# A change to a kernel

A Trainium2 kernel in raw Bass. Each change is traced through the code before it is run; then its result is given, and at the end why.

## The inputs

From the reference program:

~~~python
kernel_name = 'mk_xattn_ffn_d1_seqx_r2_c568e7'
~~~

The reference program's inputs, by name, type and shape:

~~~text
x: float32 [8, 512, 512]
ctx_1024: float32 [8, 512, 512]
L0_xattn_Wq: float32 [512, 512]
L0_xattn_bq: float32 [512]
L0_xattn_Wk: float32 [512, 512]
L0_xattn_bk: float32 [512]
L0_xattn_Wv: float32 [512, 512]
L0_xattn_bv: float32 [512]
L0_xattn_Wo: float32 [512, 512]
L0_xattn_bo: float32 [512]
L0_ffn_w_gate: float32 [1536, 512]
L0_ffn_w_up: float32 [1536, 512]
L0_ffn_w_down: float32 [512, 1536]
~~~

## The kernel

This version passes the check below. Parts that the changes do not touch are left out, as marked.

~~~python
from contextlib import ExitStack
import concourse.bass as bass
import numpy as np
from concourse import mybir
from concourse.alu_op_type import AluOpType as ALU
F32, F16, BF16 = mybir.dt.float32, mybir.dt.float16, mybir.dt.bfloat16
I16, U16 = mybir.dt.int16, mybir.dt.uint16
ACT = mybir.ActivationFunctionType
AXX = mybir.AxisListType.X
P = 128
B, S, E = 8, 512, 512
H, D = 16, 32
I = 1536
C = E // P
ST = S // P
# ... lines 16 to 21 left out
X_UP = 16.0
W_UP = 256.0
QK_UP = 8.0
PROJ_DOWN = 1.0 / (X_UP * W_UP)
# ... lines 26 to 33 left out
class Count:
    def __init__(self, sem):
        self.sem, self.n, self.turn, self.growth = sem, 0, None, 0
    def value(self, back=0):
        assert self.turn is None or self.n > back
        return self.n - back if self.turn is None else self.turn * self.growth + (self.n - back)
    def up(self, k=1):
        self.n += k
        return self.value()
    def enter(self, turn, growth):
        self.turn, self.growth, self.entered = turn, growth, self.n
    def leave(self, turns):
        assert self.n - self.entered == self.growth, (self.sem, self.n - self.entered, self.growth)
        self.turn, self.n = None, self.n + (turns - 1) * self.growth
def wait(eng, count_or_sem, value=None, past=None):
    sem = count_or_sem.sem if isinstance(count_or_sem, Count) else count_or_sem
    if value is None:
        value = count_or_sem.value()
    if not isinstance(value, int) or value > 0:
        eng.wait_ge(sem, value)
        if past and not isinstance(value, int):
            eng.sem_inc(past, 1)
class Batch:
    def __init__(self, c, turn=None):
        self.c, self.turn, self.par = c, turn, c % 2
    def index(self):
        return self.c if self.turn is None else self.turn * 2 + self.c
    def step(self, k):
        return Batch(self.c + k, self.turn)
def weight_stage(nc, wf, attn_w, wf_parts, wa_parts):
    N = 3 * IC // 2
    NB = 2 * 512 // BLOCK
    with ExitStack() as ctx:
        def sb(n, s, d):
            return ctx.enter_context(nc.sbuf_tensor("w_" + n, s, d))
# ... lines 69 to 78 left out
        def sem(n):
            return ctx.enter_context(nc.semaphore("w_" + n))
# ... lines 81 to 84 left out
        s_hi = sem("hi")
        s_lo = sem("lo")
# ... lines 87 to 90 left out
        with nc.Block() as block:
# ... lines 92 to 178 left out
            def _(pe):
                pe.wait_ge(s_id, 2)
                def pair(k, n, first):
                    pe.wait_ge(s_q, n * 5 + 5)
                    if not first:
                        pe.wait_ge(s_lo, n - 1)
# ... lines 185 to 194 left out
def attention_stage(nc, x, ctxT, wa_parts, biases, rope, x1, xn2T, peak):
    with ExitStack() as ctx:
        def sb(n, s, d):
            return ctx.enter_context(nc.sbuf_tensor("a_" + n, s, d))
        def sem(n):
            return ctx.enter_context(nc.semaphore("a_" + n))
        W = {m: sb("W" + m, [P, 2, C, E], F16) for m in "qkvo"}
        b_q, b_k, b_v = (sb("b" + m, [P, C], F32) for m in "qkv")
        b_o = sb("bo", [P, E], F32)
        cos, sin = sb("cos", [P, S], F32), sb("sin", [P, S], F32)
        xt = sb("xt", [P, ST, E], F32)
# ... lines 206 to 212 stand in the diff
        rot = sb("rot", [P, 2, S], F32)
        qkp = sb("qkp", [P, 2, C, S], F16)
        qs = [sb(f"qs{k}", [P, C, HG, S], F16) for k in range(2)]
        ks = [sb(f"ks{k}", [P, C, HG, S], F16) for k in range(2)]
        v = sb("v", [P, ST, E], F32)
        pt = sb("pt", [P, 10, S], F32)
        rden, att = sb("rden", [P, S], F32), sb("att", [P, S], F32)
        aop = [sb(f"aop{k}", [P, 2, C, S], F16) for k in range(2)]
        mx = sb("mx", [P, ST, HG], F32)
# ... lines 222 to 233 left out
        proj = [ps(f"proj{k}") for k in range(2)]
        sc = [ps(f"sc{k}") for k in range(2)]
        sct = [ps(f"sct{k}") for k in range(2)]
        ps_o, ps_d = ps("o"), ps("d")
        s_const = sem("const")
        s_w = sem("w")
        s_dc = sem("dve_const")
        s_x, s_c = sem("x_in"), sem("c_in")
        s_ln = sem("ln_stats")
        s_rstd = sem("ln_rstd")
        s_xn = sem("xn")
        s_chi, s_clo = sem("c_hi"), sem("c_lo")
# ... lines 246 to 252 stand in the diff
        s_sfull, s_sread = sem("sc_full"), sem("sc_read")
        s_m = sem("m_parts")
        s_min = sem("m_placed")
        s_tfull, s_exp = sem("sct_full"), sem("exp")
        s_pv, s_pvread, s_norm = sem("pv"), sem("pv_read"), sem("norm")
        s_aohi, s_aolo = sem("ao_hi"), sem("ao_lo")
        s_res, s_resb = sem("resid_in"), sem("resid_bias")
        s_x1, s_ln2, s_rstd2, s_xn2, s_peak = sem("x1"), sem("ln2_stats"), sem("ln2_rstd"), sem("xn2"), sem("peak")
        s_x1out = [sem(f"x1_out{k}") for k in range(2)]
# ... lines 262 to 271 stand in the diff
            turn(Batch(0), False, True)
            turn(Batch(1), True, True)
            with eng.Fori(0, PAIRS_LOOPED) as i:
                for c in counts:
                    c.enter(i, growth[c.sem])
                turn(Batch(2, i), True, True)
                turn(Batch(3, i), True, True)
            for c in counts:
                c.leave(PAIRS_LOOPED)
            turn(Batch(6), True, True)
            turn(Batch(7), True, False)
            turn(Batch(8), True, False)
        def order(b, has_prev, has_next):
# ... lines 285 to 297 stand in the diff
        def heads_blocks(pair, transposed):
            a, z = 2 * pair, 2 * pair + 1
            if transposed:
                return [[(a, 0, 0)], [(a, 1, 0), (a, 3, 384)], [(z, 0, 0)], [(z, 1, 0), (z, 3, 384)],
                        [(a, 2, 0), (z, 2, 256)]]
# ... lines 303 to 309 left out
        s_past = {e: sem(f"past_{e}") for e in ("sp", "pool", "dve", "act")}
        with nc.Block() as block:
            @block.sync
            def _(sp):
                def sp_wait(*what):
                    wait(sp, *what, past=s_past["sp"])
# ... lines 316 to 320 left out
                sp.dma_start(cos[:], rope[0]).then_inc(s_w, 16)
                sp.dma_start(sin[:], rope[1]).then_inc(s_w, 16)
                full, sread, x1c, lo = (Count(s) for s in (s_full, s_sread, s_x1, s_lo))
                evac, clo = Count(s_evac), Count(s_clo)
                x1out, xn2out = [Count(s) for s in s_x1out], Count(s_xn2out)
                counts = [full, sread, x1c, lo, evac, clo, *x1out, xn2out]
                def turn(b, has_prev, has_next):
                    for kind, t, *arg in order(b, has_prev, has_next):
                        if kind == "load":
# ... lines 330 to 333 left out
                            sp.dma_start(xt[:], x[t.index()].rearrange("(s p) e -> p s e", p=P)).then_inc(s_x, 16)
                            sp_wait(clo)
                            sp.dma_start(ct[:], ctxT[t.index()].rearrange("(c p) t -> p c t", p=P)).then_inc(s_c, 16)
# ... lines 337 to 344 left out
                        elif kind == "k_end":
                            sp_wait(lo)
                            stack(sp, ks[t.par], qkp, ROLE_K, s_kst)
                        elif kind == "q_end":
                            sp_wait(lo)
                            stack(sp, qs[t.par], qkp, ROLE_Q, s_qst)
                        elif kind == "scores":
                            sread.up(10)
                        elif kind == "rows":
                            sp_wait(s_sread, sread.up())
                            for part in range(2):
                                sp.dma_start(qs[t.par][KROWS + part:KROWS + part + 1, arg[0], :, :],
                                             mrow[part * HG:(part + 1) * HG, :]).then_inc(s_min, 16)
                        elif kind == "out":
                            full.up(len(arg[0])), evac.up(len(arg[0]))
# ... lines 360 to 365 stand in the diff
                                sp_wait(s_x1, x1c.up())
# ... lines 367 to 378 stand in the diff
                sp_wait(xn2out)
            @block.gpsimd
            def _(pool):
                def pool_wait(*what):
                    wait(pool, *what, past=s_past["pool"])
# ... lines 384 to 392 left out
                    pool.affine_select(out=t[:], in_=t[:], compare_op=ALU.not_equal, fill=1.0, base=0,
                                       pattern=[[-1, P]], channel_multiplier=1).then_inc(s_const, 1)
                pool.affine_select(out=mask_s[:], in_=mask_s[:], compare_op=ALU.is_ge, fill=MASKED, base=0,
                                   pattern=[[-1, P]], channel_multiplier=1).then_inc(s_const, 1)
# ... lines 397 to 413 stand in the diff
                            pool_wait(s_ln, ln.up(8))
                            pool_wait(xn1)
                            pool.tensor_scalar(rstd[:], mv[:, :, 1], EPS, None, ALU.add).then_inc(s_rstd, 1)
                            pool_wait(s_rstd, rstdc.up())
# ... lines 418 to 451 stand in the diff
                                pool.tensor_scalar(rstd2[:, st:st + 1], mv2[:, st, 1:2], EPS, None,
                                                   ALU.add).then_inc(s_rstd2, 1)
                                pool_wait(s_rstd2, rstd2c.up())
                                pool.tensor_tensor(rstd2[:, st:st + 1], rstd2[:, st:st + 1], power[:, 0:1],
                                                   ALU.pow).then_inc(s_rstd2, 1)
                                rstd2c.up()
                run(pool, counts, turn)
# ... lines 459 to 469 stand in the diff
                            wait(act, s_c, c_in.up(16))
                            act.activation(cp[:, 0], ct[:], ACT.Copy, scale=X_UP).then_inc(s_chi, 1)
                            clo.up()
                        elif kind == "x":
# ... lines 474 to 479 stand in the diff
                            bias = b_k if kind == "k" else b_q
                            for eo in arg[0]:
                                wait(act, s_full, full.up())
                                wait(act, s_lo, lo.value(3))
# ... lines 484 to 493 stand in the diff
                                if u == 0:
# ... lines 495 to 505 stand in the diff
                                act.activation(sum1[st % 2], proj[st % 2][:], ACT.Copy,
                                               scale=PROJ_DOWN).then_inc(s_evac, 1)
                                x1out[st % 2].up(16)
                                xn2c.up()
# ... lines 510 to 543 stand in the diff
                    wait(dve, s_hi, hi.up())
                    dve.tensor_tensor(dst[:, 1, item % 4], tmp[:, item % 4], dst[:, 0, item % 4],
                                      ALU.subtract).then_inc(s_lo, 1)
                    lo.up()
                def norm_x1(st):
# ... lines 549 to 555 stand in the diff
                    pk.up()
                def turn(b, has_prev, has_next):
                    for kind, t, *arg in order(b, has_prev, has_next):
                        if kind == "norm_x":
                            wait(dve, s_x, x_in.up(16))
                            wait(dve, xn)
                            for st in range(ST):
                                dve.bn_stats(stats[:, st], xt[:, st]).then_inc(s_ln, 1)
                            for st in range(ST):
                                wait(dve, s_ln, ln.up(), past=s_past["dve"])
                                dve.bn_aggr(mv[:, st], stats[:, st]).then_inc(s_ln, 1)
                            ln.up(4)
                            wait(dve, s_rstd, rstdc.up(2))
                            for st in range(ST):
                                dve.tensor_scalar(xt[:, st], xt[:, st], mv[:, st, 0:1], rstd[:, st:st + 1],
                                                  ALU.subtract, ALU.mult).then_inc(s_xn, 1)
                            xn.up(4)
                        elif kind == "c_parts":
                            wait(dve, s_chi, chi.up())
                            dve.scalar_tensor_tensor(cp[:, 1], ct[:], X_UP, cp[:, 0], ALU.mult,
                                                     ALU.subtract).then_inc(s_clo, 1)
                        elif kind == "x":
                            for ec in range(C):
                                evac.up()
                                low(ec, xp)
                        elif kind in "kq":
                            for eo in arg[0]:
                                rotate(eo)
                                if eo > 0:
                                    rope_sum(eo - 1)
                                if eo > 1:
                                    low(eo - 2, qkp)
                        elif kind in ("k_end", "q_end"):
                            rope_sum(3)
                            low(2, qkp)
# ... lines 591 to 595 left out
                        elif kind == "scores":
                            wait(dve, mc)
                            for pair in range(2):
                                for blocks in heads_blocks(pair, False):
                                    wait(dve, s_sfull, sfull.up())
# ... lines 601 to 608 left out
                                    last.then_inc(s_sread, 1)
                                    sread.up()
                            wait(dve, sread)
                            dve.tensor_scalar(mp[:, :, 0], mx[:], -1.0 / M_DOWN, None, ALU.mult).then_inc(s_m, 1)
                            wait(dve, s_m, mc.up())
                            dve.scalar_tensor_tensor(mp[:, :, 1], mx[:], -1.0 / M_DOWN, mp[:, :, 0],
                                                     ALU.mult, ALU.subtract).then_inc(s_m, 1)
                            mc.up()
                        elif kind == "rows":
                            wait(dve, s_sfull, sfull.up())
                            wait(dve, minn)
                            bank = sc[(sfull.n - 1) % 2]
# ... lines 621 to 641 stand in the diff
                                wait(dve, s_evac, evac.up())
                                wait(dve, s_resb, resb.up())
                                dve.tensor_tensor(sum1[st % 2], sum1[st % 2], resid, ALU.add).then_inc(s_x1, 1)
                                wait(dve, s_x1, x1c.up())
                                wait(dve, xn2c)
                                dve.bn_stats(stats2[:, st], sum1[st % 2]).then_inc(s_ln2, 1)
# ... lines 648 to 655 stand in the diff
                run(dve, counts, turn)
                wait(dve, pk)
            @block.tensor
            def _(pe):
                evac, xn, lo, clo, kst, qst = (Count(s) for s in (s_evac, s_xn, s_lo, s_clo, s_kst, s_qst))
                sread, mc, minn, exp, pvr, aolo, xn2c = (Count(s) for s in (s_sread, s_m, s_min, s_exp, s_pvread, s_aolo, s_xn2))
# ... lines 662 to 668 stand in the diff
                    return proj[(evac.n - 1) % 2]
                def product(bank, left, right):
                    n = 0
                    for c in range(C):
                        for a, z in ((0, 0), (0, 1), (1, 0)):
                            last = pe.matmul(bank[:], left(a, c), right(z, c), start=n == 0, stop=n == 3 * C - 1)
                            n += 1
                    last.then_inc(s_full, 1)
                def turn(b, has_prev, has_next):
                    for kind, t, *arg in order(b, has_prev, has_next):
                        if kind == "x":
                            wait(pe, s_xn, xn.up(4))
# ... lines 681 to 686 left out
                        elif kind == "k":
                            if arg[0][0] == 0:
                                wait(pe, s_clo, clo.up())
# ... lines 690 to 730 left out
                        elif kind == "exp":
                            g = arg[0]
                            wait(pe, s_min, minn.up(32))
                            for pair in range(2):
                                for blocks in heads_blocks(pair, True):
                                    exp.up()
                                    wait(pe, s_exp, exp.value(2))
# ... lines 738 to 744 left out
                                    last.then_inc(s_tfull, 1)
                        elif kind == "pv":
                            g = arg[0]
                            wait(pe, exp)
                            wait(pe, pvr)
                            where = {}
                            for pair in range(2):
                                for u, blocks in enumerate(heads_blocks(pair, True)):
                                    for j, tb, col in blocks:
                                        where[j, tb] = (pair * 5 + u, col)
                            for tb in range(ST):
                                w = S - tb * P
                                for dst in (ps_o, ps_d):
                                    for j in range(HG):
                                        u, col = where[j, tb]
                                        head = (HG * g + j) * D
                                        left = v[:, tb, head:head + D] if dst is ps_o else ones[:]
# ... lines 762 to 773 stand in the diff
                        elif kind == "xn2":
                            wait(pe, s_xn2, xn2c.up(4))
                            for st in range(ST):
                                bank = next_bank()
                                for ec in range(C):
                                    last = pe.transpose(bank[:, ec * P:(ec + 1) * P], xt[:, st, ec * P:(ec + 1) * P], ident[:])
                                last.then_inc(s_full, 1)
                run(pe, counts, turn)
# ... lines 782 to 805 left out
class Scalars:
    def __init__(self, dve, table, sem):
        self.dve, self.table, self.sem, self.n = dve, table, sem, 0
    def col(self, k):
        return self.table[:, k:k + 1]
# ... lines 811 to 814 left out
    def quantisation(self, top, unit, scale, inverse):
        dve, col = self.dve, self.col
# ... lines 817 to 820 left out
        self.after(dve.tensor_scalar(col(TMP), col(top), col(unit), 1.0 / QMAX_A, ALU.mult, ALU.mult))
        self.after(dve.tensor_scalar(col(scale), col(TMP), TINY, None, ALU.max))
        self.after(dve.reciprocal(col(TMP), col(scale)))
        self.after(dve.tensor_tensor(col(inverse), col(TMP), col(unit), ALU.mult))
def gate_stage(nc, wf_parts, xn2T, x_int, g_raw, table, peak_x, peak_g):
    with ExitStack() as ctx:
        def sb(n, s, d):
            return ctx.enter_context(nc.sbuf_tensor("g_" + n, s, d))
# ... lines 829 to 835 stand in the diff
        top = sb("top", [P, 2 * CH], F32)
        bank = [ctx.enter_context(nc.psum_tensor(f"g_bank{k}", [P, S], F32)) for k in range(RING)]
        s_w, s_ready, s_max, s_sc = sem("w"), sem("ready"), sem("max"), sem("scalars")
        s_x = [sem(f"x{k}") for k in range(2)]
        s_xst = [sem(f"xst{k}") for k in range(2)]
        s_int, s_hi, s_lo = sem("int"), sem("hi"), sem("lo")
        s_full, s_evac, s_top, s_peak = sem("full"), sem("evac"), sem("top"), sem("peak")
# ... lines 843 to 845 left out
        s_past = {e: sem(f"past_{e}") for e in ("sp", "pool", "dve", "act")}
        with nc.Block() as block:
            @block.sync
            def _(sp):
                def sp_wait(*what):
                    wait(sp, *what, past=s_past["sp"])
                ints, lo, evac, full = Count(s_int), Count(s_lo), Count(s_evac), Count(s_full)
                def load(k, t):
                    sp_wait(s_int, ints.value(1))
                    ints.up()
                    sp.dma_start(xn[k][:], xn2T[t]).then_inc(s_x[k], 16)
# ... lines 857 to 880 left out
            def _(act):
                ints, full, xst, st, tops = (Count(s_int), Count(s_full), [Count(s) for s in s_xst],
                                             [Count(s) for s in s_st], Count(s_top))
                def turn(t, last):
                    for k in range(2):
# ... lines 886 to 889 left out
                        act.activation(xp[k][:, 0], xi[k][:], ACT.Copy).then_inc(s_hi, 1)
                        for c in range(CH):
                            wait(act, st[c % 2])
                            wait(act, s_top, tops.value(1))
                            st[c % 2].up(16)
                            tops.up()
                            for j in range(PIECES):
                                wait(act, s_full, full.up())
                                act.activation(stage[c % 2][:, j], bank[(c * PIECES + j) % RING][:],
                                               ACT.Copy).then_inc(s_evac, 1)
                tiles_in_pairs(act, [ints, full, *xst, *st, tops], growth, turn)
            @block.vector
            def _(dve):
                sc = Scalars(dve, table, s_sc)
                x, hi, ints, evac, tops, peak, lo = ([Count(s) for s in s_x], Count(s_hi), Count(s_int), Count(s_evac),
                                                     Count(s_top), Count(s_peak), Count(s_lo))
                sc.after(dve.memset(peak_g[:], 0.0))
                dve.tensor_reduce(sc.col(TOP), peak_x[:], AXX, ALU.max).then_inc(s_ready, 1)
                dve.wait_ge(s_max, 1)
                sc.quantisation(X_MAX, None, X_S, X_INV)
                sc.after(dve.tensor_scalar(sc.col(X_UNIT), sc.col(X_S), 1.0 / W_UP, None, ALU.mult))
                def turn(t, last):
                    wait(dve, peak)
# ... lines 913 to 919 stand in the diff
                        for c in range(CH):
                            wait(dve, s_evac, evac.up(PIECES))
                            n = k * CH + c
                            dve.tensor_reduce(top[:, n:n + 1], stage[c % 2][:].rearrange("p a n -> p (a n)"), AXX,
# ... lines 924 to 926 left out
                    dve.tensor_tensor(peak_g[:], peak_g[:], top[:], ALU.max).then_inc(s_peak, 1)
# ... lines 928 to 931 left out
            def _(pe):
                lo, evac = Count(s_lo), Count(s_evac)
                def turn(t, last):
                    for k in range(2):
                        wait(pe, s_lo, lo.up())
                        for ic in range(IC):
# ... lines 938 to 940 left out
                            wait(pe, s_evac, evac.value(RING))
                            three_pass_product(pe, bank[ic % RING][:], C, lambda a, c: w[:, ic, a, c],
                                               lambda z, c: xp[k][:, z, c]).then_inc(s_full, 1)
                tiles_in_pairs(pe, [lo, evac], growth, turn)
def up_stage(nc, wf_parts, x_int, g_raw, u_raw, table, peak_g, peak_u, peak_f, gq):
    with ExitStack() as ctx:
        def sb(n, s, d):
            return ctx.enter_context(nc.sbuf_tensor("u_" + n, s, d))
        def sem(n):
            return ctx.enter_context(nc.semaphore("u_" + n))
        w = sb("w", [P, IC, 2, C, P], F16)
        xp = [sb(f"xp{k}", [P, 2, C, S], F16) for k in range(2)]
# ... lines 953 to 962 left out
        s_full, s_evac, s_top, s_peak = sem("full"), sem("evac"), sem("top"), sem("peak")
# ... lines 964 to 967 left out
        s_past = {e: sem(f"past_{e}") for e in ("sp", "pool", "dve", "act")}
        with nc.Block() as block:
            @block.sync
            def _(sp):
                def sp_wait(*what):
                    wait(sp, *what, past=s_past["sp"])
# ... lines 974 to 976 left out
                full, evac, gqc = Count(s_full), Count(s_evac), Count(s_gq)
# ... lines 978 to 997 left out
            def _(act):
                full, tops, ftop, gqc = Count(s_full), Count(s_top), Count(s_ftop), Count(s_gq)
                st, g = [Count(s) for s in s_st], [Count(s) for s in s_g]
                act.wait_ge(s_set, 1)
                def turn(t, last):
                    for k in range(2):
                        for c in range(CH):
# ... lines 1005 to 1010 left out
                            act.activation(ints, raw[c % 2][:], ACT.Copy,
                                           scale=table[:, G_INV:G_INV + 1]).then_inc(s_gq, 1)
# ... lines 1013 to 1019 left out
                            act.activation(sig[c % 2][:], ints, ACT.Sigmoid,
                                           scale=table[:, G_S:G_S + 1]).then_inc(s_sig, 1)
                tiles_in_pairs(act, [full, tops, ftop, gqc, *st, *g], growth, turn)
            @block.vector
            def _(dve):
                sc = Scalars(dve, table, s_sc)
# ... lines 1026 to 1070 left out
def peak_stage(nc, u_raw, table, peak_u, peak_f, peak_o, gq):
    with ExitStack() as ctx:
        def sb(n, s, d):
            return ctx.enter_context(nc.sbuf_tensor("p_" + n, s, d))
        def sem(n):
            return ctx.enter_context(nc.semaphore("p_" + n))
# ... lines 1077 to 1084 left out
        s_sig, s_sigq, s_f, s_fq, s_uq, s_o, s_top, s_peak = (
# ... lines 1086 to 1088 left out
        s_past = {e: sem(f"past_{e}") for e in ("sp", "pool", "dve", "act")}
# ... lines 1090 to 1092 left out
                def sp_wait(*what):
                    wait(sp, *what, past=s_past["sp"])
# ... lines 1095 to 1166 left out
def down_stage(nc, wf_parts, u_raw, x1, out, table, peak_o, gq):
    with ExitStack() as ctx:
        def sb(n, s, d):
            return ctx.enter_context(nc.sbuf_tensor("d_" + n, s, d))
        def sem(n):
            return ctx.enter_context(nc.semaphore("d_" + n))
# ... lines 1173 to 1177 left out
        res = [sb(f"res{k}", [P, E], F32) for k in range(2)]
# ... lines 1179 to 1183 left out
        s_uq, s_oi, s_hi, s_lo, s_pass, s_full, s_y = (sem(n) for n in ("uq", "oi", "hi", "lo", "pass", "full", "y"))
        growth = {**{s: 2 * CH for s in (s_uq, s_oi, s_hi, s_lo)}, s_pass: 2 * (CH - 1), s_full: 2 * ST, s_y: 2 * ST,
                  **{s: 16 * CH for s in s_u}, **{s: 16 * ST for s in s_r + s_out}}
        s_past = {e: sem(f"past_{e}") for e in ("sp", "pool", "dve", "act")}
        with nc.Block() as block:
            @block.sync
            def _(sp):
                def sp_wait(*what):
                    wait(sp, *what, past=s_past["sp"])
# ... lines 1193 to 1204 left out
                def rows(t):
# ... lines 1206 to 1225 left out
            def _(act):
                u, oi_c, passed, full = [Count(s) for s in s_u], Count(s_oi), Count(s_pass), Count(s_full)
                def turn(t, last):
                    for k in range(2):
                        for c in range(CH):
                            wait(act, s_u[c % 2], u[c % 2].up(16))
                            wait(act, oi_c)
                            act.activation(uq[:], raw[c % 2][:], ACT.Copy,
                                           scale=table[:, U_INV:U_INV + 1]).then_inc(s_uq, 1)
# ... lines 1235 to 1245 left out
            def _(dve):
                sc = Scalars(dve, table, s_sc)
# ... lines 1248 to 1251 left out
                uqc, hi, lo, full, r, y = (Count(s_uq), Count(s_hi), Count(s_lo), Count(s_full),
# ... lines 1253 to 1263 left out
                def rows(t):
# ... lines 1265 to 1278 left out
            def _(pe):
                lo, y = Count(s_lo), Count(s_y)
                pe.wait_ge(s_w, 16 * CH)
                def turn(t, last):
                    for k in range(2):
                        banks = [bank[k * ST + st] for st in range(ST)]
                        wait(pe, s_y, y.value(ST))
                        y.up(ST)
                        for c in range(CH):
                            wait(pe, s_lo, lo.up())
                            for st in range(ST):
# ... lines 1290 to 1300 left out
                                elif st == ST - 1:
                                    last.then_inc(s_pass, 1)
                tiles_in_pairs(pe, [lo, y], growth, turn)
def block_program(nc, x, ctxT, wf, attn_w, b_qkv, b_o, rope, out):
    def scratch(name, shape, dtype):
        return nc.dram_tensor("scratch_" + name, shape, dtype, kind="Internal").ap()
# ... lines 1307 to 1313 stand in the diff
    with ExitStack() as ctx:
        def sb(name, shape, dtype):
            return ctx.enter_context(nc.sbuf_tensor(name, shape, dtype))
        peak_x = sb("peak_x", [P, ST], F32)
        weight_stage(nc, wf.rearrange("(n k) p c -> n k p c", k=2), attn_w,
                     wf_parts.rearrange("(n k) p a c -> n k p a c", k=2), wa_parts)
        attention_stage(nc, x, ctxT, wa_parts, [b_qkv[0], b_qkv[1], b_qkv[2], b_o], rope, x1, xn2T, peak_x)
# ... lines 1321 to 1327 left out
def rope_tables():
    inv = (np.float32(1.0) / np.float32(10000.0) ** (np.arange(0, D, 2, dtype=np.float32) / np.float32(D))).astype(np.float32)
    angle = inv[:, None] * np.arange(S, dtype=np.float32)[None, :]
    cos, sin = np.cos(angle), np.sin(angle)
# ... lines 1332 to 1353 left out
~~~

## The check

Each version is built for the chip and then run in the instruction-level simulator with its race detector on. The run must end, and the outputs must be finite and agree with the reference within bounds. A version can fail by a data race, a semaphore race, a deadlock, NaN or inf, wrong values, a read of memory that it has not written, or a refusal by the build. The simulator fills memory that was never written with NaN and refuses most reads of bytes that still belong to an earlier tile.

## Change 1, to the kernel above

~~~diff
--- before.py
+++ after.py
@@ -206,7 +206,6 @@
         ct = sb("ct", [P, C, S], F32)
         sum1 = [ct[:, k] for k in range(2)]
         resid = ct[:, 2]
-        xn2_out = ct[:, 3]
         xp = sb("xp", [P, 2, C, S], F16)
         cp = sb("cp", [P, 2, C, S], F16)
         tmp = sb("tmp", [P, 4, S], F32)
@@ -246,7 +245,7 @@
         s_full = sem("proj_full")
         s_evac = sem("proj_evac")
         s_rot = sem("rotated")
-        s_mul = sem("rope_mul")
+        s_cos, s_mul = sem("times_cos"), sem("rot_times_sin")
         s_sum = sem("rope_sum")
         s_hi, s_lo = sem("hi"), sem("lo")
         s_kst, s_qst = sem("k_stacked"), sem("q_stacked")
@@ -262,10 +261,10 @@
         s_xn2out = sem("xn2_out")
         growth = {
             s_x: 32, s_c: 32, s_ln: 16, s_rstd: 4, s_xn: 8, s_chi: 2, s_clo: 2, s_full: 48, s_evac: 48,
-            s_rot: 16, s_mul: 32, s_sum: 16, s_hi: 24, s_lo: 24, s_kst: 384, s_qst: 384,
-            s_sfull: 88, s_sread: 88, s_m: 16, s_min: 256, s_tfull: 80, s_exp: 80, s_pv: 8, s_pvread: 8,
+            s_rot: 16, s_cos: 16, s_mul: 16, s_sum: 16, s_hi: 24, s_lo: 24, s_kst: 384, s_qst: 384,
+            s_sfull: 88, s_sread: 88, s_m: 16, s_min: 256, s_tfull: 80, s_exp: 80, s_pv: 8, s_pvread: 16,
             s_norm: 16, s_aohi: 8, s_aolo: 8, s_res: 128, s_resb: 8, s_x1: 8, s_ln2: 16, s_rstd2: 16,
-            s_xn2: 8, s_peak: 10, s_x1out[0]: 64, s_x1out[1]: 64, s_xn2out: 128,
+            s_xn2: 8, s_peak: 10, s_x1out[0]: 64, s_x1out[1]: 64, s_xn2out: 32,
         }
         def run(eng, counts, turn):
             turn(Batch(-1), False, True)
@@ -285,13 +284,14 @@
             here, n, p = 0 <= b.c < B, b.step(1), b.step(-1)
             for step in (
                 ("load", n), ("exp", b, 0), ("norm_x", n), ("c_parts", n), ("pv", b, 0), ("scores", b, 1),
-                ("x", n), ("rows", b, 1), ("ao_low", b, 0), ("out", p, (0, 1)),
-                ("exp", b, 1), ("out", p, (2, 3)), ("out_end", p), ("pv", b, 1), ("scores", b, 2),
-                ("k", n, (0, 1)), ("rows", b, 2), ("ao_low", b, 1), ("k", n, (2, 3)), ("k_end", n),
-                ("exp", b, 2), ("xn2", p), ("q", n, (0,)), ("pv", b, 2), ("scores", b, 3), ("q", n, (1, 2)),
-                ("rows", b, 3), ("ao_low", b, 2), ("q", n, (3,)), ("q_end", n),
-                ("exp", b, 3), ("pv", b, 3), ("v", n, (0, 1, 2)), ("ao_low", b, 3),
-                ("scores", n, 0), ("v", n, (3,)), ("rows", n, 0),
+                ("x", n), ("ao_norm", b, 0), ("rows", b, 1), ("out", p, (0, 1)), ("ao_parts", b, 0),
+                ("exp", b, 1), ("out", p, (2, 3)), ("pv", b, 1), ("out_end", p), ("scores", b, 2),
+                ("k", n, (0, 1)), ("rows", b, 2), ("ao_norm", b, 1), ("k", n, (2, 3)),
+                ("exp", b, 2), ("k_end", n), ("ao_parts", b, 1), ("xn2", p), ("q", n, (0,)), ("pv", b, 2),
+                ("scores", b, 3), ("q", n, (1, 2)),
+                ("rows", b, 3), ("ao_norm", b, 2), ("q", n, (3,)),
+                ("exp", b, 3), ("q_end", n), ("ao_parts", b, 2), ("pv", b, 3), ("v", n, (0, 1, 2)),
+                ("ao_norm", b, 3), ("scores", n, 0), ("ao_parts", b, 3), ("v", n, (3,)), ("rows", n, 0),
             ):
                 if step[1] is b and here or step[1] is n and has_next or step[1] is p and has_prev:
                     yield step
@@ -360,6 +360,7 @@
                             for st in arg[0]:
                                 if st == 0:
                                     sp_wait(clo)
+                                    sp_wait(xn2out)
                                 sp_wait(x1c)
                                 rows = slice(st * P, (st + 1) * P)
                                 sp.dma_start(resid, x[t.index(), rows, :]).then_inc(s_res, 16)
@@ -367,12 +368,10 @@
                                 sp.dma_start(x1[t.index(), rows, :], sum1[st % 2]).then_inc(s_x1out[st % 2], 16)
                                 x1out[st % 2].up(16)
                         elif kind == "xn2":
-                            for st in range(ST):
-                                full.up()
-                                sp_wait(s_evac, evac.up())
-                                sp.dma_start(xn2T[t.index()][:, :, st * P:(st + 1) * P],
-                                             xn2_out.rearrange("p (c n) -> p c n", c=C)).then_inc(s_xn2out, 16)
-                                xn2out.up(16)
+                            full.up(ST)
+                            sp_wait(s_evac, evac.up(ST))
+                            sp.dma_start(xn2T[t.index()], ct[:]).then_inc(s_xn2out, 16)
+                            xn2out.up(16)
                 run(sp, counts, turn)
                 for c in x1out:
                     sp_wait(c)
@@ -397,17 +396,9 @@
                 pool.affine_select(out=mask_t[:], in_=mask_t[:], compare_op=ALU.is_ge, fill=MASKED, base=0,
                                    pattern=[[1, P]], channel_multiplier=-1).then_inc(s_const, 1)
                 pool.wait_ge(s_w, 160)
-                ln, evac, rotc, summ, kst, qst = (Count(s) for s in (s_ln, s_evac, s_rot, s_sum, s_kst, s_qst))
-                rstdc, norm, res, ln2, rstd2c = (Count(s) for s in (s_rstd, s_norm, s_res, s_ln2, s_rstd2))
-                xn1 = Count(s_xn)
-                counts = [ln, evac, rotc, summ, kst, qst, rstdc, norm, res, ln2, rstd2c, xn1]
-                def multiply(item):
-                    pool_wait(s_rot, rotc.up())
-                    pool.tensor_tensor(tmp[:, item % 4], tmp[:, item % 4], cos[:], ALU.mult).then_inc(s_mul, 1)
-                    pool.tensor_tensor(rot[:, item % 2], rot[:, item % 2], sin[:], ALU.mult).then_inc(s_mul, 1)
-                def high(item):
-                    pool_wait(s_sum, summ.up())
-                    pool.tensor_copy(qkp[:, 0, item % 4], tmp[:, item % 4]).then_inc(s_hi, 1)
+                ln, rotc, rstdc, res, ln2, rstd2c, xn1 = (
+                    Count(s) for s in (s_ln, s_rot, s_rstd, s_res, s_ln2, s_rstd2, s_xn))
+                counts = [ln, rotc, rstdc, res, ln2, rstd2c, xn1]
                 def turn(b, has_prev, has_next):
                     for kind, t, *arg in order(b, has_prev, has_next):
                         if kind == "norm_x":
@@ -418,34 +409,12 @@
                             pool.tensor_tensor(rstd[:], rstd[:], power[:], ALU.pow).then_inc(s_rstd, 1)
                             rstdc.up()
                             xn1.up(4)
-                        elif kind == "x":
-                            for ec in range(C):
-                                pool_wait(s_evac, evac.up())
-                                pool.tensor_copy(xp[:, 0, ec], tmp[:, ec]).then_inc(s_hi, 1)
                         elif kind in "kq":
                             for eo in arg[0]:
-                                evac.up()
-                                multiply(eo)
-                                if eo == 0:
-                                    pool_wait(qst if kind == "k" else kst)
-                                else:
-                                    high(eo - 1)
-                        elif kind == "k_end":
-                            high(3)
-                            kst.up(192)
-                        elif kind == "q_end":
-                            high(3)
-                            qst.up(192)
-                        elif kind == "v":
-                            evac.up(len(arg[0]))
-                        elif kind == "xn2":
-                            evac.up(4)
-                        elif kind == "pv":
-                            pool_wait(s_norm, norm.up(2))
-                            pool.tensor_copy(aop[t.par][:, 0, arg[0]], att[:]).then_inc(s_aohi, 1)
+                                pool_wait(s_rot, rotc.up())
+                                pool.tensor_tensor(rot[:, eo % 2], rot[:, eo % 2], sin[:], ALU.mult).then_inc(s_mul, 1)
                         elif kind == "out":
                             for st in arg[0]:
-                                evac.up()
                                 pool_wait(s_res, res.up(16))
                                 pool.tensor_tensor(resid, resid, b_o[:], ALU.add).then_inc(s_resb, 1)
                                 pool_wait(s_ln2, ln2.up(2))
@@ -459,11 +428,15 @@
             @block.scalar
             def _(act):
                 full, lo, xn2c, clo = (Count(s) for s in (s_full, s_lo, s_xn2, s_clo))
-                tfull, pv, c_in = Count(s_tfull), Count(s_pv), Count(s_c)
+                tfull, pv, c_in, summ, norm, aolo = (Count(s) for s in (s_tfull, s_pv, s_c, s_sum, s_norm, s_aolo))
+                kst, qst = Count(s_kst), Count(s_qst)
                 x1out, xn2out = [Count(s) for s in s_x1out], Count(s_xn2out)
-                counts = [full, lo, xn2c, clo, tfull, pv, c_in, *x1out, xn2out]
+                counts = [full, lo, xn2c, clo, tfull, pv, c_in, summ, norm, aolo, kst, qst, *x1out, xn2out]
                 act.wait_ge(s_w, 160)
-                act.wait_ge(s_dc, 3)
+                act.wait_ge(s_dc, 4)
+                def high(item):
+                    wait(act, s_sum, summ.up())
+                    act.activation(qkp[:, 0, item], tmp[:, item], ACT.Copy).then_inc(s_hi, 1)
                 def turn(b, has_prev, has_next):
                     for kind, t, *arg in order(b, has_prev, has_next):
                         if kind == "c_parts":
@@ -474,6 +447,7 @@
                             for ec in range(C):
                                 wait(act, s_full, full.up())
                                 wait(act, s_lo, lo.value(3))
+                                act.activation(xp[:, 0, ec], proj[ec % 2][:], ACT.Copy, scale=X_UP).then_inc(s_hi, 1)
                                 act.activation(tmp[:, ec], proj[ec % 2][:], ACT.Copy, scale=X_UP).then_inc(s_evac, 1)
                                 lo.up()
                         elif kind in "kq":
@@ -484,10 +458,18 @@
                                 act.activation(tmp[:, eo], proj[eo % 2][:], ACT.Identity, bias=bias[:, eo:eo + 1],
                                                scale=PROJ_DOWN * QK_UP).then_inc(s_evac, 1)
                                 lo.up()
+                                if eo == 2:
+                                    wait(act, qst if kind == "k" else kst)
+                                if eo >= 2:
+                                    high(eo - 2)
+                        elif kind in ("k_end", "q_end"):
+                            high(2)
+                            high(3)
+                            (kst if kind == "k_end" else qst).up(192)
                         elif kind == "v":
                             for tb in arg[0]:
                                 wait(act, s_full, full.up())
-                                act.activation(v[:, tb], proj[tb % 2][:], ACT.Copy, scale=PROJ_DOWN).then_inc(s_evac, 1)
+                                act.activation(v[:, tb], proj[tb % 2][:], ACT.Copy, scale=PROJ_DOWN * X_UP).then_inc(s_evac, 1)
                         elif kind == "exp":
                             for u in range(10):
                                 wait(act, s_tfull, tfull.up())
@@ -495,11 +477,22 @@
                                     wait(act, pv)
                                 act.activation(pt[:, u], sct[u % 2][:], ACT.Exp, scale=EXP_SCALE).then_inc(s_exp, 1)
                         elif kind == "pv":
-                            pv.up()
+                            wait(act, s_pv, pv.up())
+                            wait(act, aolo)
+                            act.activation(att[:], ps_o[:], ACT.Copy).then_inc(s_pvread, 1)
+                            act.activation(rden[:], ps_d[:], ACT.Copy).then_inc(s_pvread, 1)
+                        elif kind == "ao_parts":
+                            g = arg[0]
+                            wait(act, s_norm, norm.up(2))
+                            act.activation(aop[t.par][:, 0, g], att[:], ACT.Identity,
+                                           bias=b_v[:, g:g + 1]).then_inc(s_aohi, 1)
+                            aolo.up()
                         elif kind == "out":
                             for st in arg[0]:
                                 wait(act, s_full, full.up())
                                 wait(act, clo)
+                                if st == 0:
+                                    wait(act, xn2out)
                                 wait(act, x1out[st % 2])
                                 if st >= 2:
                                     wait(act, s_xn2, xn2c.value(1))
@@ -510,34 +503,38 @@
                         elif kind == "xn2":
                             for st in range(ST):
                                 wait(act, s_full, full.up())
-                                wait(act, xn2out)
-                                act.activation(xn2_out, proj[st % 2][:], ACT.Copy).then_inc(s_evac, 1)
-                                xn2out.up(16)
+                                for c in x1out:
+                                    wait(act, c)
+                                act.activation(ct[:, st], proj[st % 2][:], ACT.Copy).then_inc(s_evac, 1)
+                            xn2out.up(16)
                 run(act, counts, turn)
             @block.vector
             def _(dve):
                 x_in, rstdc, ln, xn = Count(s_x), Count(s_rstd), Count(s_ln), Count(s_xn)
                 hi, evac, mul, summ, rotc = Count(s_hi), Count(s_evac), Count(s_mul), Count(s_sum), Count(s_rot)
                 chi, lo, sfull, sread, mc, minn = (Count(s) for s in (s_chi, s_lo, s_sfull, s_sread, s_m, s_min))
-                pvc, pvr, norm, aohi, resb = Count(s_pv), Count(s_pvread), Count(s_norm), Count(s_aohi), Count(s_resb)
-                aolo = Count(s_aolo)
+                pvr, norm, aohi, resb = Count(s_pvread), Count(s_norm), Count(s_aohi), Count(s_resb)
+                cosc, aolo = Count(s_cos), Count(s_aolo)
                 x1c, ln2, rstd2c, xn2c, pk = Count(s_x1), Count(s_ln2), Count(s_rstd2), Count(s_xn2), Count(s_peak)
                 counts = [x_in, rstdc, ln, xn, hi, evac, mul, summ, rotc, chi, lo, sfull, sread, mc, minn,
-                          pvc, pvr, norm, aohi, resb, x1c, ln2, rstd2c, xn2c, pk, aolo]
+                          pvr, norm, aohi, resb, x1c, ln2, rstd2c, xn2c, pk, aolo, cosc]
                 dve.memset(peak[:], 0.0).then_inc(s_dc, 1)
                 for k in range(2):
                     dve.memset(ks[k][KROWS:P, :, :, :], M_DOWN)
                 dve.wait_ge(s_w, 160)
-                for t in (b_q, b_k):
-                    last = dve.tensor_scalar(t[:], t[:], QK_UP, None, ALU.mult).then_inc(s_dc, 1)
+                for t, up in ((b_q, QK_UP), (b_k, QK_UP), (b_v, X_UP)):
+                    dve.tensor_scalar(t[:], t[:], up, None, ALU.mult).then_inc(s_dc, 1)
                 def rotate(item):
                     wait(dve, s_evac, evac.up())
                     wait(dve, summ, past=s_past["dve"])
                     dve.stream_shuffle(rot[:, item % 2], tmp[:, item % 4],
                                        [(d + D // 2) % D for d in range(D)]).then_inc(s_rot, 1)
                     rotc.up()
+                    wait(dve, s_rot, rotc.value())
+                    dve.tensor_tensor(tmp[:, item % 4], tmp[:, item % 4], cos[:], ALU.mult).then_inc(s_cos, 1)
                 def rope_sum(item):
-                    wait(dve, s_mul, mul.up(2))
+                    wait(dve, s_cos, cosc.up())
+                    wait(dve, s_mul, mul.up())
                     dve.tensor_tensor(tmp[:, item % 4], tmp[:, item % 4], rot[:, item % 2], ALU.add).then_inc(s_sum, 1)
                     summ.up()
                 def low(item, dst):
@@ -549,7 +546,9 @@
                     wait(dve, s_rstd2, rstd2c.up(2))
                     dve.tensor_scalar(xt[:, st], sum1[st % 2], mv2[:, st, 0:1], rstd2[:, st:st + 1],
                                       ALU.subtract, ALU.mult).then_inc(s_xn2, 1)
-                    wait(dve, s_xn2, xn2c.up())
+                    xn2c.up()
+                def top_x1(st):
+                    wait(dve, s_xn2, xn2c.value())
                     wait(dve, s_peak, pk.value())
                     dve.tensor_reduce(peak_b[:, st:st + 1], xt[:, st], AXX, ALU.max,
                                       apply_absolute_value=True).then_inc(s_peak, 1)
@@ -621,21 +620,17 @@
                             dve.tensor_copy(mrow[:], bank[0:2 * HG, 0:S // 2].bitcast(F16)).then_inc(s_sread, 1)
                             sread.up()
                             minn.up(32)
-                        elif kind == "pv":
-                            wait(dve, s_pv, pvc.up())
-                            wait(dve, pvr)
-                            dve.reciprocal(rden[:], ps_d[:]).then_inc(s_norm, 1)
+                        elif kind == "ao_norm":
+                            wait(dve, s_pvread, pvr.up(2))
+                            dve.reciprocal(rden[:], rden[:]).then_inc(s_norm, 1)
                             wait(dve, s_norm, norm.up())
-                            wait(dve, aolo)
-                            dve.tensor_tensor(att[:], ps_o[:], rden[:], ALU.mult).then_inc(s_pvread, 1)
-                            wait(dve, s_pvread, pvr.up())
-                            dve.tensor_scalar(att[:], att[:], b_v[:, arg[0]:arg[0] + 1], X_UP, ALU.add,
-                                              ALU.mult).then_inc(s_norm, 1)
+                            dve.tensor_tensor(att[:], att[:], rden[:], ALU.mult).then_inc(s_norm, 1)
                             norm.up()
-                        elif kind == "ao_low":
+                        elif kind == "ao_parts":
+                            g = arg[0]
                             wait(dve, s_aohi, aohi.up())
-                            dve.tensor_tensor(aop[t.par][:, 1, arg[0]], att[:], aop[t.par][:, 0, arg[0]],
-                                              ALU.subtract).then_inc(s_aolo, 1)
+                            dve.scalar_tensor_tensor(aop[t.par][:, 1, g], att[:], b_v[:, g:g + 1], aop[t.par][:, 0, g],
+                                                     ALU.add, ALU.subtract).then_inc(s_aolo, 1)
                             aolo.up()
                         elif kind == "out":
                             for st in arg[0]:
@@ -648,8 +643,11 @@
                                 wait(dve, s_ln2, ln2.up(), past=s_past["dve"])
                                 dve.bn_aggr(mv2[:, st], stats2[:, st]).then_inc(s_ln2, 1)
                                 ln2.up()
+                                if st > 0:
+                                    top_x1(st - 1)
                                 norm_x1(st)
                         elif kind == "out_end":
+                            top_x1(3)
                             wait(dve, pk)
                             dve.tensor_tensor(peak[:], peak[:], peak_b[:], ALU.max).then_inc(s_peak, 1)
                             pk.up()
@@ -662,7 +660,7 @@
                 counts = [evac, xn, lo, clo, kst, qst, sread, mc, minn, exp, pvr, aolo, xn2c]
                 pe.wait_ge(s_const, 12)
                 pe.wait_ge(s_w, 160)
-                pe.wait_ge(s_dc, 3)
+                pe.wait_ge(s_dc, 4)
                 def next_bank():
                     evac.up()
                     wait(pe, s_evac, evac.value(2))
@@ -762,12 +760,12 @@
                                         last = pe.matmul(dst[j * D:(j + 1) * D, tb * P:S], left, pt[:, u, col:col + w],
                                                          start=tb == 0, stop=tb == ST - 1)
                             last.then_inc(s_pv, 1)
-                            pvr.up()
-                        elif kind == "ao_low":
+                            pvr.up(2)
+                        elif kind == "ao_parts":
                             aolo.up()
                         elif kind == "out":
                             if arg[0][0] == 0:
-                                wait(pe, s_aolo, aolo.value(1) if b.c < B else aolo.value())
+                                wait(pe, aolo)
                             for st in arg[0]:
                                 cols = slice(st * P, (st + 1) * P)
                                 product(next_bank(), lambda a, c: aop[t.par][:, a, c, cols], lambda z, c: W["o"][:, z, c])
@@ -829,7 +827,7 @@
         def sem(n):
             return ctx.enter_context(nc.semaphore("g_" + n))
         w = sb("w", [P, IC, 2, C, P], F16)
-        xn = [sb(f"xn{k}", [P, C, S], F32) for k in range(2)]
+        xn = [sb(f"xn{k}", [P, ST, C * P], F32) for k in range(2)]
         xi = [sb(f"xi{k}", [P, C, S], I16) for k in range(2)]
         xp = [sb(f"xp{k}", [P, 2, C, S], F16) for k in range(2)]
         stage = [sb(f"stage{k}", [P, PIECES, S], F32) for k in range(2)]
@@ -913,7 +911,9 @@
                     for k in range(2):
                         wait(dve, s_x[k], x[k].up(16))
                         wait(dve, s_lo, lo.value(1))
-                        dve.tensor_scalar(xi[k][:], xn[k][:], sc.col(X_INV), None, ALU.mult).then_inc(s_int, 1)
+                        dve.tensor_scalar(xi[k][:].rearrange("p c (s n) -> p c s n", s=ST),
+                                          xn[k][:].rearrange("p s (c n) -> p c s n", c=C),
+                                          sc.col(X_INV), None, ALU.mult).then_inc(s_int, 1)
                         wait(dve, s_hi, hi.up())
                         dve.tensor_tensor(xp[k][:, 1], xi[k][:], xp[k][:, 0], ALU.subtract).then_inc(s_lo, 1)
                         lo.up()
@@ -1307,7 +1307,7 @@
     wf_parts = scratch("wf_parts", [3 * IC, P, 2, 512], F16)
     wa_parts = scratch("wa_parts", [4, P, 2, C, E], F16)
     x1 = scratch("x1", [B, S, E], F32)
-    xn2T = scratch("xn2T", [B, P, C, S], F32)
+    xn2T = scratch("xn2T", [B, P, ST, C * P], F32)
     x_int = scratch("x_int", [T, P, 2, C, S], F16)
     g_raw = scratch("g_raw", [T, CH, P, CW], F32)
     u_raw = scratch("u_raw", [T, CH, P, CW], F32)
~~~

### Trace

1. The hunks in order.
- `xn2_out` is dropped; `ct[:, 3]` loses that name.
- `s_cos` is added; growth becomes `s_cos` 16, `s_mul` 16, `s_pvread` 16, `s_xn2out` 32.
- `order`: `ao_low` is split into `ao_norm` and `ao_parts`; `k_end`, `q_end` and `out_end` move.
- SP: a wait on `xn2out` at "out"; one DMA of `ct` per batch at "xn2".
- Pool: `multiply`, `high`, the `xp` copy and the `aop` copy go; only the `sin` product stays for k/q.
- Act: gains `high`, the `xp[:, 0, ec]` write, the reads of `ps_o`/`ps_d`, and `ao_parts`; `v` is scaled by `X_UP`.
- DVE: `b_v` is scaled by `X_UP`; the `cos` product, `top_x1`, `ao_norm` and `ao_parts` appear.
- PE: `s_dc` 4, `pvr.up(2)`, `wait(pe, aolo)`.
- Gate stage and scratch: `xn` and `xn2T` become `[.., ST, C * P]`.

2. Growth. k and q give 4 items each per turn, so 16 `s_cos` and 16 `s_mul` per two turns. Eight "pv" steps give 16 `s_pvread`, and eight "ao_norm" steps give 16 `s_norm`. `s_xn2out` is one DMA of 16 per turn, 32 per pair. `s_hi` is 4 + 4 + 4 = 12 per turn, 24 per pair, all now from Act. `s_evac` stays at 24 per turn. `s_dc` is one memset plus three biases, 4. The constants agree.

3. The "x" step. Does a wait on `s_hi` still say that `tmp` is ready? Before the change, Pool did `pool_wait(s_evac, evac.up())` and then copied `tmp[:, ec]` to `xp[:, 0, ec]` with `.then_inc(s_hi, 1)`. Hence `s_hi` stood behind Act's completed write of `tmp`. That block is removed, and its wait goes with it.

Now Act issues, for `ec` = 0:
`act.activation(xp[:, 0, ec], proj[ec % 2][:], ..., scale=X_UP).then_inc(s_hi, 1)`, then
`act.activation(tmp[:, ec], proj[ec % 2][:], ..., scale=X_UP).then_inc(s_evac, 1)`.
The increment of `s_hi` belongs to the first instruction and fires when that one completes. The write of `tmp[:, 0]` comes after it and reports only on `s_evac`.

4. DVE's side of the same step. The unchanged code is `evac.up()` followed by `low(ec, xp)`. The `evac.up()` only advances the Python count; it emits no wait. `low` does `wait(dve, s_hi, hi.up())` and then `dve.tensor_tensor(dst[:, 1, item % 4], tmp[:, item % 4], dst[:, 0, item % 4], ALU.subtract)`.

First trip, turn `Batch(-1)`, `ec` = 0: `s_hi` reaches 1 at the end of the `xp` write; DVE is released and reads `tmp[:, 0]` while Act is about to write, or is writing, `tmp[:, 0]`. Middle trip, `ec` = 2: DVE waits for `s_hi` >= 3, which does imply Act's earlier `tmp[:, 1]` was issued, but not that `tmp[:, 2]` was. Last trip, `ec` = 3: `s_hi` 4, again ahead of `s_evac` 4.

5. Could another wait order the two? Just before `low`, DVE has no wait on `s_evac` for this item. `s_lo` runs from DVE to Act: `wait(act, s_lo, lo.value(3))` guards slot reuse only, and for `ec` = 0 to 3 in the first turn it asks for zero or less. The `norm_x` and `c_parts` waits concern `xt`, `ct` and `cp`. The next DVE wait on `s_evac` is in `rotate`, after all four `low` calls. The Trainium skill describes the engines as independent streams that meet only through semaphores, so nothing orders the write of `tmp[:, ec]` with the read. This is an unordered pair in every turn that has "x", from the first.

6. `high` for k and q. Act waits `s_sum` and writes `qkp[:, 0, item]`; DVE's `low` then reads `tmp` that DVE itself summed before `s_sum`. Act waits `qst` or `kst` at `eo == 2`, before `high(0)`, so the earlier stack's reads of `qkp` are over. `low(0)` needs `s_hi` from there. Ordered.

7. `rot` and `tmp` products. DVE waits for `s_rot` before multiplying `tmp` by `cos`, so the shuffle has read it; Pool multiplies `rot` by `sin` after `s_rot`. `rope_sum` waits for `s_cos` and `s_mul`. `rotate(2)` waits `summ` at item 0 included, covering `rot[:, 0]`. Ordered.

8. Attention output. Act "pv" waits `s_pv` and `aolo`, so `att` and `rden` are free; PE's next "pv" waits for both reads of `ps_o` and `ps_d` by `pvr.up(2)`. With `v` and `b_v` both times `X_UP`, the high and low parts have the earlier value. "out" p 0 precedes `ao_parts` b 0 in `order`, so `wait(pe, aolo)` means all four parts of p. Both engines walk the same order, so no cycle shows.

9. `ct`. At "xn2" Act waits both `x1out` counts before overwriting `sum1`; the transposes come after `s_xn2` of all rows, hence after `resid` was read. SP's "out" and Act's "out" wait `xn2out`. The load's lines 330 to 333 are left out, so its guard is not judged.

10. Gate stage. SP's DMA of `ct` stores `[P, ST, C * P]`; the read view `"p s (c n) -> p c s n"` and the `xi` view `"p c (s n) -> p c s n"` match in shape and index.

11. Weighing. Steps 3 to 5 leave one certain fault: Act's write of `tmp[:, ec]` and DVE's read in `low(ec, xp)`, unordered in the first turn and on every schedule. Stale or NaN data in `tmp` would be a consequence, but the detector meets the unordered accesses first. The forecast is a data race.

Verdict before the run: it fails with a data race (chance of passing: 3 in 100).

### Result

The version failed with a data race.

~~~text
RaceCondition: Single-core race (core 0)
READ(a_tmp) without proper synchronization with prior op WRITE(a_tmp) which is Activation instruction #25, but this READ is only synchronized with Activation instructions through #24.
Prior Instruction I-1364 : ACT Activation out=[dt.float32@a_tmp_set:[[2048, 128], [1, 512]]] in=[dt.float32@a_proj0_set:[[512, 128], [1, 512]], 0, 16, 0] func=ActivationFunctionType.Copy  update:S[a_proj_evac]++1
Current Instruction I-3065 : DVE TensorTensor wait:S[a_hi]>=1 out=[dt.float16@a_xp_set+2048:[[4096, 128], [1, 512]]] in=[dt.float32@a_tmp_set:[[2048, 128], [1, 512]], dt.float16@a_xp_set:[[4096, 128], [1, 512]]] op=AluOpType.subtract  update:S[a_lo]++1
~~~

## Trying a fix

Steps 3 to 5 found it: I-1364 is the `tmp[:, 0]` write (Activation #25, reports on `s_evac`); I-3065, in `low`, waits only for `a_hi` >= 1, reaching #24. DVE must wait for `s_evac`; swapping Act's writes would free `proj` before its second read.

~~~diff
--- before.py
+++ after.py
@@ -576,5 +576,5 @@
                         elif kind == "x":
                             for ec in range(C):
-                                evac.up()
+                                wait(dve, s_evac, evac.up())
                                 low(ec, xp)
                         elif kind in "kq":
~~~

Each `low(ec, xp)` now starts after Act's write of `tmp[:, ec]`, and its `s_hi` wait stays. The count is the one `rotate` already uses, so growth does not change. Act writes `tmp` without waiting for this DVE item, so no cycle arises. The remaining risk is a fault the first race hid, perhaps around `ct` at the load, whose guard is left out; the other printed pairs look ordered. Chance of passing: 82 in 100.

The patched version passed the check.

The run confirms the cause: with DVE waiting on `s_evac` before each `low(ec, xp)`, the check passes, though the patched version was not run on a chip. The patch cures the fault and adds no order beyond what the read of `tmp` needs; it gives up no part of the change, and the printed code shows no second place to mend. The forecast's doubt about the `ct` load rested on left-out lines; the run reported no fault there.

## Why change 1 failed

A semaphore speaks for the instruction that raises it and for what is ordered before that instruction, not for a later one on the same engine. The rule rests on the Trainium skill's architecture page: engines are ordered only by semaphores, and unsynced access to one memory is a real hazard.

The bare `evac.up()` was safe while Pool's copy stood between the two engines. A chip would be exposed to stale reads too (not run).

The trace in hindsight. The forecast was right, by the real cause; steps 3 to 5 decided it. Recounting `s_hi` (12 per turn), `s_evac` (24 per turn) and `s_dc` (4) gives the same numbers.

Step 5 is false in part: "The next DVE wait on `s_evac` is in `rotate`". That holds for the first two turns; in a turn with "out" for the previous batch, those steps come between "x" and "k", and their `wait(dve, s_evac, evac.up())` is next. It still follows all four `low` calls, so the finding stands.

Step 1 is loose where it says that `ao_low` is split: `ao_norm` takes over the product that DVE formed at "pv", and `ao_parts` takes over `ao_low` and Pool's copy into `aop`. Nothing in the verdict rests on this.

Step 9 left the load's guard to unprinted lines. The patched version keeps the rest of the change and passes, so the check found no fault in what steps 6 to 10 weigh; no run tested those hunks alone.

To carry over. When a change moves a producer to another engine, list the waits that the deleted block performed, and check that, for each buffer a reader reads, one of its waits counts the write of that buffer or something ordered after that write, and not only an earlier instruction on the writer's engine.
